# Start-up of the graph kernel: signalling of the cleared adjacency sections, padding of the bitonic sort, and early initialisation of its buffers

A Trainium2 kernel in raw Bass, reviewed for correctness before it was run.

## The reference

~~~python
import numpy as np
import jax
import jax.numpy as jnp
def _softmax(x, axis=-1):
    return jax.nn.softmax(x, axis=axis)
def _gelu(x):
    return jax.nn.gelu(x, approximate=True)
def _silu(x):
    return jax.nn.silu(x)
def _sigmoid(x):
    return jax.nn.sigmoid(x)
def _layernorm(x, axis=-1, eps=1e-05):
    m = jnp.mean(x, axis=axis, keepdims=True)
    v = jnp.var(x, axis=axis, keepdims=True)
    return (x - m) / jnp.sqrt(v + eps)
def _scatter_add(tgt, idx, src, axis=0):
    return tgt.at[idx].add(src)
def _segment_sum(src, seg, n):
    return jax.ops.segment_sum(src, seg, n)
kernel_name = 'mk_gnn_resnorm_d4_gnn_r16_58fa3b'
def setup_inputs(seed: int=0):
    np.random.seed(seed)
    _w = jnp.asarray
    def _rec_inputs():
        import jax
        import jax.numpy as jnp
        _gk = jax.random.key(seed)
        x = -0.0003713 + 1 * jax.random.normal(jax.random.fold_in(_gk, 1), (6250, 128), jnp.float32)
        src = jax.random.randint(jax.random.fold_in(_gk, 2), (100000,), 0, 6250, jnp.int32)
        dst = jax.random.randint(jax.random.fold_in(_gk, 3), (100000,), 0, 6250, jnp.int32)
        _o = jnp.argsort(dst, stable=True)
        src = src[_o]
        dst = dst[_o]
        edge_weight = jax.random.uniform(jax.random.fold_in(_gk, 12), (100000,), jnp.float32, 0.0, 0.999999)
        return (x, src, dst, edge_weight)
    x, src, dst, edge_weight = _rec_inputs()
    def _L0_gnn_setup():
        import jax, jax.numpy as jnp
        import numpy as np
        N_NODES = 6250
        def _gcn_norm(edge_index, num_nodes):
            src, dst = (edge_index[0], edge_index[1])
            loop = jnp.arange(num_nodes, dtype=src.dtype)
            src = jnp.concatenate([src, loop])
            dst = jnp.concatenate([dst, loop])
            ones = jnp.ones(src.shape[0], dtype=jnp.float32)
            deg = jax.ops.segment_sum(ones, dst, num_segments=num_nodes)
            dinv = jnp.where(deg > 0, jax.lax.rsqrt(deg), 0.0)
            norm = dinv[src] * dinv[dst]
            return (src, dst, norm)
        def _gcn_layer(x, W, b, src, dst, norm, num_nodes):
            h = x @ W
            msg = h[src] * norm[:, None]
            out = jax.ops.segment_sum(msg, dst, num_segments=num_nodes)
            return out + b
        key = jax.random.key(seed)
        ks = jax.random.split(key, 5)
        F_in, H = (128, 128)
        x = jax.random.normal(ks[0], (N_NODES, F_in), dtype=jnp.float32)
        edge_index = jax.random.randint(ks[1], (2, 100000), 0, N_NODES, dtype=jnp.int64)
        s = 1.0 / np.sqrt(F_in)
        W1 = jax.random.normal(ks[2], (F_in, H), dtype=jnp.float32) * s
        W2 = jax.random.normal(ks[3], (H, H), dtype=jnp.float32) * s
        W3 = jax.random.normal(ks[4], (H, H), dtype=jnp.float32) * s
        b1 = jnp.zeros((H,), jnp.float32)
        b2 = jnp.zeros((H,), jnp.float32)
        b3 = jnp.zeros((H,), jnp.float32)
        return {'x': x, 'edge_index': edge_index, 'W1': W1, 'b1': b1, 'W2': W2, 'b2': b2, 'W3': W3, 'b3': b3}
    _L0_gnn_all = _L0_gnn_setup()
    _L0_gnn_in = {k: v for k, v in _L0_gnn_all.items() if k in ('W1', 'b1', 'W2', 'b2', 'W3', 'b3')}
    del _L0_gnn_all
    def _L1_gnn_setup():
        import jax, jax.numpy as jnp
        import numpy as np
        N, E = (3125, 100000)
        IN_CH, HEADS, OUT_PER_HEAD = (128, 4, 32)
        NEG_SLOPE = 0.2
        key = jax.random.key(seed)
        ks = jax.random.split(key, 10)
        HC = HEADS * OUT_PER_HEAD
        glorot = lambda k, shape: jax.random.uniform(k, shape, jnp.float32, -1.0, 1.0) * jnp.sqrt(6.0 / (shape[0] + shape[-1]))
        return {'x': jax.random.normal(ks[0], (N, IN_CH), jnp.float32), 'edge_index': jax.random.randint(ks[1], (2, E), 0, N), 'edge_weight': jax.random.uniform(ks[2], (E,), jnp.float32), 'Wl': glorot(ks[3], (IN_CH, HC)), 'bl': jnp.zeros((HC,), jnp.float32), 'Wr': glorot(ks[4], (IN_CH, HC)), 'br': jnp.zeros((HC,), jnp.float32), 'We': glorot(ks[5], (1, HC)), 'att': glorot(ks[6], (HEADS, OUT_PER_HEAD)), 'bias': jnp.zeros((HC,), jnp.float32)}
    _L1_gnn_all = _L1_gnn_setup()
    _L1_gnn_in = {k: v for k, v in _L1_gnn_all.items() if k in ('Wl', 'bl', 'Wr', 'br', 'We', 'att', 'bias')}
    del _L1_gnn_all
    def _L2_gnn_setup():
        import jax, jax.numpy as jnp
        import numpy as np
        N_NODES = 3125
        N_EDGES = 100000
        IN_DIM, HID_DIM, OUT_DIM = (128, 256, 128)
        def _sage_conv(x, src, dst, Wl, bl, Wr, n_nodes):
            agg = jax.ops.segment_sum(x[src], dst, num_segments=n_nodes)
            deg = jax.ops.segment_sum(jnp.ones_like(dst, dtype=x.dtype), dst, num_segments=n_nodes)
            mean = agg / jnp.maximum(deg, 1.0)[:, None]
            return mean @ Wl + bl + x @ Wr
        key = jax.random.key(seed)
        ks = jax.random.split(key, 8)
        x = jax.random.normal(ks[0], (N_NODES, IN_DIM), dtype=jnp.float32)
        edge_index = jax.random.randint(ks[1], (2, N_EDGES), 0, N_NODES, dtype=jnp.int64)
        s = 0.05
        Wl1 = jax.random.normal(ks[2], (IN_DIM, HID_DIM), dtype=jnp.float32) * s
        bl1 = jnp.zeros((HID_DIM,), dtype=jnp.float32)
        Wr1 = jax.random.normal(ks[3], (IN_DIM, HID_DIM), dtype=jnp.float32) * s
        Wl2 = jax.random.normal(ks[4], (HID_DIM, OUT_DIM), dtype=jnp.float32) * s
        bl2 = jnp.zeros((OUT_DIM,), dtype=jnp.float32)
        Wr2 = jax.random.normal(ks[5], (HID_DIM, OUT_DIM), dtype=jnp.float32) * s
        return {'x': x, 'edge_index': edge_index, 'Wl1': Wl1, 'bl1': bl1, 'Wr1': Wr1, 'Wl2': Wl2, 'bl2': bl2, 'Wr2': Wr2}
    _L2_gnn_all = _L2_gnn_setup()
    _L2_gnn_in = {k: v for k, v in _L2_gnn_all.items() if k in ('Wl1', 'bl1', 'Wr1', 'Wl2', 'bl2', 'Wr2')}
    del _L2_gnn_all
    def _L3_gnn_setup():
        import jax, jax.numpy as jnp
        import numpy as np
        N_NODES = 3125
        N_EDGES = 37500
        D = 128
        key = jax.random.key(seed)
        k1, k2, k3, k4, k5, k6 = jax.random.split(key, 6)
        x = jax.random.normal(k1, (N_NODES, D), dtype=jnp.float32)
        edge_index = jax.random.randint(k2, (2, N_EDGES), 0, N_NODES, dtype=jnp.int64)
        bound = 1.0 / np.sqrt(D)
        W1 = jax.random.uniform(k3, (D, D), minval=-bound, maxval=bound, dtype=jnp.float32)
        b1 = jax.random.uniform(k4, (D,), minval=-bound, maxval=bound, dtype=jnp.float32)
        W2 = jax.random.uniform(k5, (D, D), minval=-bound, maxval=bound, dtype=jnp.float32)
        b2 = jax.random.uniform(k6, (D,), minval=-bound, maxval=bound, dtype=jnp.float32)
        return {'x': x, 'edge_index': edge_index, 'W1': W1, 'b1': b1, 'W2': W2, 'b2': b2}
    _L3_gnn_all = _L3_gnn_setup()
    _L3_gnn_in = {k: v for k, v in _L3_gnn_all.items() if k in ('W1', 'b1', 'W2', 'b2')}
    del _L3_gnn_all
    return {'x': x, 'src': src, 'dst': dst, 'edge_weight': edge_weight, 'L0_gnn_W1': _L0_gnn_in['W1'], 'L0_gnn_b1': _L0_gnn_in['b1'], 'L0_gnn_W2': _L0_gnn_in['W2'], 'L0_gnn_b2': _L0_gnn_in['b2'], 'L0_gnn_W3': _L0_gnn_in['W3'], 'L0_gnn_b3': _L0_gnn_in['b3'], 'L1_gnn_Wl': _L1_gnn_in['Wl'], 'L1_gnn_bl': _L1_gnn_in['bl'], 'L1_gnn_Wr': _L1_gnn_in['Wr'], 'L1_gnn_br': _L1_gnn_in['br'], 'L1_gnn_We': _L1_gnn_in['We'], 'L1_gnn_att': _L1_gnn_in['att'], 'L1_gnn_bias': _L1_gnn_in['bias'], 'L2_gnn_Wl1': _L2_gnn_in['Wl1'], 'L2_gnn_bl1': _L2_gnn_in['bl1'], 'L2_gnn_Wr1': _L2_gnn_in['Wr1'], 'L2_gnn_Wl2': _L2_gnn_in['Wl2'], 'L2_gnn_bl2': _L2_gnn_in['bl2'], 'L2_gnn_Wr2': _L2_gnn_in['Wr2'], 'L3_gnn_W1': _L3_gnn_in['W1'], 'L3_gnn_b1': _L3_gnn_in['b1'], 'L3_gnn_W2': _L3_gnn_in['W2'], 'L3_gnn_b2': _L3_gnn_in['b2']}
def reference(x, src, dst, edge_weight, L0_gnn_W1, L0_gnn_b1, L0_gnn_W2, L0_gnn_b2, L0_gnn_W3, L0_gnn_b3, L1_gnn_Wl, L1_gnn_bl, L1_gnn_Wr, L1_gnn_br, L1_gnn_We, L1_gnn_att, L1_gnn_bias, L2_gnn_Wl1, L2_gnn_bl1, L2_gnn_Wr1, L2_gnn_Wl2, L2_gnn_bl2, L2_gnn_Wr2, L3_gnn_W1, L3_gnn_b1, L3_gnn_W2, L3_gnn_b2):
    import jax
    import jax.numpy as jnp
    def _L0_gnn_ref(x, edge_index, W1, b1, W2, b2, W3, b3):
        import jax, jax.numpy as jnp
        import numpy as np
        N_NODES = 6250
        def _gcn_norm(edge_index, num_nodes):
            src, dst = (edge_index[0], edge_index[1])
            loop = jnp.arange(num_nodes, dtype=src.dtype)
            src = jnp.concatenate([src, loop])
            dst = jnp.concatenate([dst, loop])
            ones = jnp.ones(src.shape[0], dtype=jnp.float32)
            deg = jax.ops.segment_sum(ones, dst, num_segments=num_nodes)
            dinv = jnp.where(deg > 0, jax.lax.rsqrt(deg), 0.0)
            norm = dinv[src] * dinv[dst]
            return (src, dst, norm)
        def _gcn_layer(x, W, b, src, dst, norm, num_nodes):
            h = x @ W
            msg = h[src] * norm[:, None]
            out = jax.ops.segment_sum(msg, dst, num_segments=num_nodes)
            return out + b
        num_nodes = x.shape[0]
        src, dst, norm = _gcn_norm(edge_index, num_nodes)
        h = _gcn_layer(x, W1, b1, src, dst, norm, num_nodes)
        h = jax.nn.relu(h)
        h = _gcn_layer(h, W2, b2, src, dst, norm, num_nodes)
        h = jax.nn.relu(h)
        h = _gcn_layer(h, W3, b3, src, dst, norm, num_nodes)
        return h
    def _L1_gnn_ref(x, edge_index, edge_weight, Wl, bl, Wr, br, We, att, bias):
        import jax, jax.numpy as jnp
        import numpy as np
        N, E = (3125, 100000)
        IN_CH, HEADS, OUT_PER_HEAD = (128, 4, 32)
        NEG_SLOPE = 0.2
        n = x.shape[0]
        H, C = att.shape
        src, dst = (edge_index[0], edge_index[1])
        loop_attr = jax.ops.segment_max(edge_weight, dst, num_segments=n)
        loop_attr = jnp.where(jnp.isfinite(loop_attr), loop_attr, 0.0)
        loop = jnp.arange(n)
        src_f = jnp.concatenate([src, loop])
        dst_f = jnp.concatenate([dst, loop])
        ea_f = jnp.concatenate([edge_weight, loop_attr])[:, None]
        x_l = (x @ Wl + bl).reshape(n, H, C)
        x_r = (x @ Wr + br).reshape(n, H, C)
        e = (ea_f @ We).reshape(-1, H, C)
        m = jax.nn.leaky_relu(x_l[src_f] + x_r[dst_f] + e, NEG_SLOPE)
        alpha = jnp.einsum('ehc,hc->eh', m, att)
        amax = jax.ops.segment_max(alpha, dst_f, num_segments=n)
        amax = jnp.where(jnp.isfinite(amax), amax, 0.0)
        aexp = jnp.exp(alpha - amax[dst_f])
        asum = jax.ops.segment_sum(aexp, dst_f, num_segments=n)
        alpha = aexp / (asum[dst_f] + 1e-16)
        out = jax.ops.segment_sum(x_l[src_f] * alpha[..., None], dst_f, num_segments=n)
        return out.reshape(n, H * C) + bias
    def _L2_gnn_ref(x, edge_index, Wl1, bl1, Wr1, Wl2, bl2, Wr2):
        import jax, jax.numpy as jnp
        import numpy as np
        N_NODES = 3125
        N_EDGES = 100000
        IN_DIM, HID_DIM, OUT_DIM = (128, 256, 128)
        def _sage_conv(x, src, dst, Wl, bl, Wr, n_nodes):
            agg = jax.ops.segment_sum(x[src], dst, num_segments=n_nodes)
            deg = jax.ops.segment_sum(jnp.ones_like(dst, dtype=x.dtype), dst, num_segments=n_nodes)
            mean = agg / jnp.maximum(deg, 1.0)[:, None]
            return mean @ Wl + bl + x @ Wr
        src, dst = (edge_index[0], edge_index[1])
        n = x.shape[0]
        h = _sage_conv(x, src, dst, Wl1, bl1, Wr1, n)
        h = jax.nn.relu(h)
        out = _sage_conv(h, src, dst, Wl2, bl2, Wr2, n)
        return out
    def _L3_gnn_ref(x, edge_index, W1, b1, W2, b2):
        import jax, jax.numpy as jnp
        import numpy as np
        N_NODES = 3125
        N_EDGES = 37500
        D = 128
        row, col = (edge_index[0], edge_index[1])
        n = x.shape[0]
        deg = jax.ops.segment_sum(jnp.ones(row.shape, dtype=x.dtype), row, num_segments=n)
        deg = jnp.maximum(deg, 1.0)[:, None]
        agg = jax.ops.segment_sum(x[col], row, num_segments=n)
        h = jax.nn.relu(agg / deg @ W1.T + b1)
        agg2 = jax.ops.segment_sum(h[col], row, num_segments=n)
        return jax.nn.relu(agg2 / deg @ W2.T + b2)
    edge_index = jnp.stack([src, dst])
    x = _layernorm(x + _L0_gnn_ref(x, edge_index, L0_gnn_W1, L0_gnn_b1, L0_gnn_W2, L0_gnn_b2, L0_gnn_W3, L0_gnn_b3), axis=-1)
    x = _layernorm(x + _L1_gnn_ref(x, edge_index, edge_weight, L1_gnn_Wl, L1_gnn_bl, L1_gnn_Wr, L1_gnn_br, L1_gnn_We, L1_gnn_att, L1_gnn_bias), axis=-1)
    x = _layernorm(x + _L2_gnn_ref(x, edge_index, L2_gnn_Wl1, L2_gnn_bl1, L2_gnn_Wr1, L2_gnn_Wl2, L2_gnn_bl2, L2_gnn_Wr2), axis=-1)
    x = _layernorm(x + _L3_gnn_ref(x, edge_index, L3_gnn_W1, L3_gnn_b1, L3_gnn_W2, L3_gnn_b2), axis=-1)
    return x
_drawn_inputs = setup_inputs
def setup_inputs(seed=0):
    import zlib
    import numpy as np
    out = dict(_drawn_inputs(seed))
    spreads = {'L0_gnn_b1': (0.0, 0.1),
     'L0_gnn_b2': (0.0, 0.1),
     'L0_gnn_b3': (0.0, 0.1),
     'L1_gnn_bl': (0.0, 0.1),
     'L1_gnn_br': (0.0, 0.632),
     'L1_gnn_bias': (0.0, 0.1),
     'L2_gnn_bl1': (0.0, 0.1),
     'L2_gnn_bl2': (0.0, 0.1)}
    factors = {'edge_weight': 5.317, 'L0_gnn_W1': 4.272, 'L1_gnn_We': 4.655, 'L3_gnn_b1': 3.666}
    for name, (base, spread) in spreads.items():
        noise = np.random.default_rng([zlib.crc32(name.encode()), seed]).standard_normal(out[name].shape)
        drawn = base * np.exp(spread * noise) if base else spread * noise
        out[name] = jnp.asarray(drawn.astype(out[name].dtype))
    for name, factor in factors.items():
        out[name] = (out[name] * factor).astype(out[name].dtype)
    return out
~~~

## The kernel before

This version passed the check below.

Parts that the change does not touch are left out, as marked.

~~~python
from contextlib import ExitStack
import concourse.bass as bass
from concourse import mybir
ALU = mybir.AluOpType
ACT = mybir.ActivationFunctionType
AX = mybir.AxisListType
F32 = mybir.dt.float32
I32 = mybir.dt.int32
U32 = mybir.dt.uint32
I16 = mybir.dt.int16
H16 = mybir.dt.float16
BF = mybir.dt.bfloat16
R32 = mybir.dt.float32r
P = 128
U = 8
RING = 4
EPS = 1e-5
FAR = 1 << 20
BIG = 1e30
FIRST = (13, 13, 12, 8, 4)
SWEEPS = (13, 13, 12, 12)
BACKS = (13, 12, 12, 12)
SPLIT = 6
MOST = 7
HALVES = 5
QUEUE = 5
TURN = 4
PIECE = 56
RECORD = PIECE + PIECE // 2
AHEAD = 4
WIDTH = 1024
def build(nc, x, src, dst, edge_weight, W1, b1, W2, b2, W3, b3, gWl, gbl, gWr, gbr, gWe, gatt, gbias,
          sWl1, sbl1, sWr1, sWl2, sbl2, sWr2, mW1, mb1, mW2, mb2, out):
    N, D = x.shape
    E = src.shape[0]
    H, HC = gatt.shape
    TILES = -(-N // P)
    CT = TILES + 1
    NC = CT * P
    CHUNKS = -(-E // P)
    VISITS = -(-(CHUNKS + TILES - 1) // (U * RING)) * U * RING
    GROUPS = VISITS // U
    ROUNDS = GROUPS // RING
    VT = -(-VISITS // P)
    COLS = -(-E // (P * 16)) * 16
    EPAD = COLS * P
    CH2 = EPAD // P
    NPAD = TILES * P
    NODES_LAST = N - (TILES - 1) * P
    TW = TILES * P
    VP = VT * P
    STEPS = COLS // U
    PIECES = COLS // PIECE
    HALF = COLS // 2
    DUMP = P * COLS
    ROWQ = NC // 256
    assert D == P and CH2 == COLS and CH2 >= CHUNKS and N + P - 1 <= NC and COLS <= WIDTH and STEPS % 2 == 0
    assert ROWQ * 256 == NC and DUMP % 256 == 0 and NPAD < 8191 and NC <= 8192 and COLS <= 2048
    assert sum(FIRST) == CT and sum(SWEEPS) == CT and sum(BACKS) == TILES and COLS % PIECE == 0 and PIECE % AHEAD == 0
    ctx = ExitStack()
    with ctx:
        def sb(name, shape, dt=F32):
            return ctx.enter_context(nc.sbuf_tensor(name, shape, dt))
        def pb(name, shape, dt=F32):
            return ctx.enter_context(nc.psum_tensor(name, shape, dt))
        def sem(name):
            return ctx.enter_context(nc.semaphore(name))
        def dram(name, shape, dt=F32):
            return nc.dram_tensor(name, shape, dt, kind="Internal").ap()
# ... lines 70 to 87 left out
        X = sb("X", [P, TILES, D])
        Z = sb("Z", [P, TILES, D])
        V = sb("V", [P, CT, D])
        EXT = H + H + 1
        GW = D + EXT
        ACROSS = U + 1
        EXT0 = -(-(TILES + ACROSS - 1) * GW // 64) * 64
        QB = 2 * 7 * P
        HALFAT = CT * 2 * P
        WIDEN = QUEUE * MOST * P
        BIGW = max(EXT0 + VISITS * EXT, 2 * TW, HALFAT + HALVES * SWEEPS[0] * P // 2)
        big_at = -(-nc.sbuf_base // 32) * 32
        big = sb("big", [P, BIGW])
        WORKW = max(WIDEN + 2 * QB, 4 * U * P + RING * U * GW)
# ... lines 102 to 115 left out
        W = sb("W", [P, 15, D])
# ... lines 117 to 150 left out
        s_none = sem("s_none")
        s_zero = [sem(f"s_zero{w}") for w in range(len(FIRST))]
        s_zeroed = sem("s_zeroed")
        s_scat = [sem(f"s_scat{j}") for j in range(AHEAD)]
        s_written = sem("s_written")
# ... lines 156 to 219 left out
        iota_i = Zi[:, 7 * COLS:7 * COLS + P]
        keys = [Vf[:, k * WIDTH:(k + 1) * WIDTH] for k in range(2)]
        same, onesw, alike, rowf = [Vf[:, 2 * WIDTH + 800 * k:2 * WIDTH + 800 * k + COLS + 1] for k in range(4)]
        firsts_i, upto, firsts_s = tzi[5][0:1, :], tz[6], tzi[6][0:1, :]
        rows = Vf[:, 0:3 * VP].rearrange("p (a g e) -> p g a e", a=3, g=VT)
# ... lines 225 to 239 left out
        OC = V
        qbuf = [work[:, WIDEN + j * QB:WIDEN + (j + 1) * QB].rearrange("p (a t n) -> p a t n", a=2, n=P) for j in range(2)]
        halves = big[:, HALFAT:HALFAT + HALVES * SWEEPS[0] * P // 2].bitcast(H16).rearrange("p (j c) -> p j c", j=HALVES)
        PARTS = ((0, TILES // 2 + 1), (TILES // 2 + 1, TILES))
        MOSTT = PARTS[0][1] * P
        turns = big[:, 0:RING * MOSTT // 2].bitcast(H16).rearrange("p (j c) -> p j c", j=RING)
        SAVED = 16 * (CT // 2) + 16
# ... lines 247 to 249 left out
        Y = big[:, TW:2 * TW].rearrange("p (t f) -> p t f", f=D)
# ... lines 251 to 282 left out
        BT = 7
        NB = TILES // BT
        assert NB * BT == TILES
        HC_N = -(-TW // 512)
        chunk_of_batch = lambda n: -(-(n + 1) * BT * P // 512) - 1
        HIDDEN = []
# ... lines 289 to 297 left out
        ORDER = ["ready", "broadcast A", "tvA", "relA", "idxA", "weights", "lanes", "degrees", "turn mW"]
        for k in range(3):
            ORDER += staggered(f"unmap {k}", f"gcn {k}")
        ORDER += [f"{name} {n}" for name in ("turn X1", "x_l", "x_r") for n in range(NB)]
        ORDER += ["rows of keys", "rows of weights"] + [f"rows of scores {h}" for h in range(H)]
        ORDER += [f"ends {q}" for q in range(5)] + [f"carries {q}" for q in range(3)]
        ORDER += ["lasts"] + [f"largest {c}" for c in range(C5)]
# ... lines 305 to 308 left out
        BATCH = {name: n for n, name in enumerate(ORDER)}
        GO = ["sources", "cells", "marks", "cuts", "firsts A", "cvA", "tvT A", "rows A", "lanes", "counted columns", "degrees",
# ... lines 311 to 313 left out
        UP = ["x1", "x_l", "x2", "x3", "h3", "x4"]
        TABLES = ["x_l", "x3", "h3"]
# ... lines 316 to 319 left out
        PASSES = 5
        SPLITS = [NB] * PASSES + [NB + 1] * 2
# ... lines 322 to 325 left out
        BACK = range(PASSES, PASSES + 2)
# ... lines 327 to 332 left out
        OTHER = PASSES - 1
# ... lines 334 to 359 left out
                skip_runtime_bounds_check_because="the row was made from sums that the shapes bound")[1]
        def bounded(engine, row, first, n, most):
            return nc.values_load_multi_w_load_instructions(row[0:1, bass.ds(first, n)], engines=[engine], min_val=0, max_val=most)[1]
        EDGES = 16 * 8
        CONSTS = 16
        SETTLED = 16 * COLS // AHEAD
        ADD0 = 4 * U
        FULL = E // COLS
        EVEN = FULL // 16 * 16
        def tail_row(engine, to, of, s):
            engine.dma_start(to[FULL:FULL + 1, 0:E - FULL * COLS],
                             of[FULL * COLS:E].rearrange("(p c) -> p c", p=1)).then_inc(s, 16)
        @block.sync
        def _(sp):
            sp.wait_ge(s_const, 3)
            for to, of in ((dst_far, dst), (src_far, src), (w_row, edge_weight)):
                for a, z in ((0, EVEN), (EVEN, FULL)):
                    sp.dma_start(to[a:z, :], of[a * COLS:z * COLS].rearrange("(p c) -> p c", c=COLS)).then_inc(s_edges, 16)
            sp.wait_ge(s_edges, EDGES)
            sp.wait_ge(s_tail, 16)
            sp.wait_ge(s_go, go("sources"))
            for to, of in ((edge_key, dst_far), (edge_oth, src_any), (edge_w, w_row)):
                sp.dma_start(to.rearrange("c e -> (c e)").rearrange("(p c) -> p c", c=COLS), of).then_inc(s_list, 16)
            sp.wait_ge(s_list, 48)
            with nc.allow_non_contiguous_dma(reason="the first key of each chunk"):
                sp.dma_start(firsts_i[:, 0:CH2], edge_key[:, 0:1].rearrange("c a -> a c")).then_inc(s_first, 16)
            sp.dma_start(X[:, 0:TILES - 1, :], x[0:(TILES - 1) * P, :].rearrange("(t p) f -> p t f", p=P)).then_inc(s_xin, 16)
            sp.dma_start(X[0:NODES_LAST, TILES - 1, :], x[(TILES - 1) * P:N, :]).then_inc(s_xin, 16)
            for k, w in enumerate((W1, W2, W3, gWl, gWr)):
                sp.dma_start(W[:, k, :], w).then_inc(s_w, 16)
            for k, w in ((5, sWl1), (7, sWr1)):
                sp.dma_start(W[:, k:k + 2, :], w.rearrange("f (a b) -> f a b", a=2)).then_inc(s_w, 16)
            for k, w in ((9, sWl2), (11, sWr2)):
                sp.dma_start(W[:, k:k + 2, :], w.rearrange("(a f) b -> f a b", a=2)).then_inc(s_w, 16)
            for k, w in ((13, mW1), (14, mW2)):
                sp.dma_start(W[:, k, :], w).then_inc(s_w, 16)
            for k, b in enumerate((b1, b2, b3, sbl2, mb1, mb2, gbl, gbr, gbias, gWe.rearrange("a b -> (a b)"), gatt.rearrange("a b -> (a b)"))):
                sp.dma_start(brow[:, k, :], b.rearrange("(a f) -> a f", a=1).to_broadcast([P, D])).then_inc(s_w, 16)
            with nc.allow_non_contiguous_dma(reason="256 numbers, one to a partition"):
                sp.dma_start(bcol[:, :], sbl1.rearrange("(a f) -> f a", a=2)).then_inc(s_w, 16)
            sp.wait_ge(s_go, go("tvT A"))
            for g in range(VT):
                for row in (tiles_row, slots_row):
                    sp.dma_start(row[:, g * P:(g + 1) * P], tvT[g:g + 1, :]).then_inc(s_tv, 16)
            sp.wait_ge(s_go, go("cuts"))
            written = bounded(mybir.EngineType.SP, ready_i, 0, len(FIRST) - 1, PIECES)
            def dense_strips(k, first=0, last=None):
                every = [(w, s) for w in range(len(sweeps_of(k))) for s in range(depth(k))]
                for w, s in every[first:last]:
                    if k == 0 and s == 0:
                        if w < len(FIRST) - 1:
                            sp.wait_ge(s_written, written[w])
                        else:
                            for j in range(AHEAD):
                                sp.wait_ge(s_scat[j], SETTLED)
                    m, tiles, c = strip_no(k, w, s), sweeps_of(k)[w], first_tile(k, w) * P
                    if m >= HALVES:
                        sp.wait_ge(s_widea, m - HALVES + 1)
                        sp.wait_ge(s_wided, m - HALVES + 1)
                    matrix = turned if k in BACK else adj
                    sp.dma_start(halves[:, m % HALVES, 0:tiles * P], matrix[s * P:(s + 1) * P, c:c + tiles * P]).then_inc(s_half[m % HALVES], 16)
            def rows_out(name, buf):
                k = TABLES.index(name)
                for n in range(NB):
                    sp.wait_ge(s_up, up(name, n))
                    sp.dma_start(tab[k][n * BT * P:(n + 1) * BT * P, :].rearrange("(t p) f -> p t f", p=P),
                                 buf[:, n * BT:(n + 1) * BT, :]).then_inc(s_tab if k == 0 else s_cols_in[n], 16)
            for k in range(3):
                dense_strips(k)
            rows_out("x_l", Z)
            sp.wait_ge(s_both, 1)
            sp.dma_start(ends_sum.rearrange("(t p) f -> p t f", p=P), sumT).then_inc(s_kept_sum, 16)
            sp.wait_ge(s_kept_sum, 16)
            for j in range(RING):
                sp.sem_inc(s_saved[j], 16)
            def save(i, j):
                a, z = PARTS[j % 2]
                sp.wait_ge(s_turn[j], i * 16 + 16)
                sp.dma_start(turned[bass.ds(i * (2 * P) + j // 2 * P, P), a * P:z * P], turns[:, j, 0:(z - a) * P]).then_inc(s_saved[j], 16)
            with sp.Fori(0, CT // 2) as i:
                for j in range(RING):
# ... lines 441 to 479 left out
        def _(pool):
# ... lines 481 to 503 left out
            def scatter(first, last):
                for b in range(first, last):
                    pool.wait_ge(s_queue[b % 2], 16 * (b // 2 + 1))
                    pool.wait_ge(s_zeroed, zeroed[b])
                    pool.sem_inc(s_pass, 1)
                    for u in range(PIECE):
                        n = b * PIECE + u
                        if n >= AHEAD:
                            pool.wait_ge(s_scat[n % AHEAD], 16 * (n // AHEAD))
                        if u == AHEAD:
                            if b:
                                pool.sem_inc(s_written, 1)
                            if b + 1 < PIECES:
                                fetch(b + 1)
# ... lines 518 to 527 left out
            for g in range(VT):
                for a, of in enumerate((edge_key, edge_oth, edge_w)):
                    to = rows if a == 2 else rowsi
                    pool.indirect_dma_start(to[:, g, a, :], None, of[:, :],
                                            bass.IndirectOffsetOnAxis(ap=cvi[:, g:g + 1].bitcast(U32), axis=0)).then_inc(s_rows, 16)
            scatter(1, PIECES)
            for j in range(AHEAD):
                pool.wait_ge(s_scat[j], SETTLED)
            pool.sem_inc(s_written, 1)
            with pool.Fori(0, ROUNDS) as i:
                for j in range(RING):
                    pool.wait_ge(s_staged, i * RING + (j + 1))
                    pool.sem_inc(s_pass, 1)
                    for u in range(U):
                        pool.indirect_dma_start(msg[:, j, u, :], None, tab[0][:, :],
# ... lines 543 to 570 left out
        def _(act):
# ... lines 572 to 574 left out
            def roots(m):
                for n in range(NB):
# ... lines 577 to 582 left out
                    act.activation(part, part, ACT.Sqrt, bias=epsb[:, :], scale=1.0 / D).then_inc(s_root, 1)
            def evacuate(name, to, n=7):
                b = BATCH[name]
                act.wait_ge(s_pe, b + 1)
                act.copy(to, pmv(b % 2, n)).then_inc(s_ev[b % 2], 1)
            def high(n, of, relu=False):
                tiles = split_tiles(n)
# ... lines 590 to 594 left out
            def widen(k, w, s):
# ... lines 596 to 599 left out
                a, z = of_scalar(k, w)
                to, of = wides[:, 2 * m % QUEUE, 0:(z - a) * P], halves[:, m % HALVES, a * P:z * P]
                if k in (OTHER - 1, OTHER):
                    act.activation(to, of, ACT.Copy, accum_out=degs[:, s, k - OTHER + 1, w:w + 1]).then_inc(s_widea, 1)
                else:
                    act.copy(to, of).then_inc(s_widea, 1)
            def flatten(k, w):
                act.wait_ge(s_used, 2 * strip_no(k, w, depth(k) - 1) + 1)
                for j, n in used_banks(k, w, 0):
                    a, z = bank_tiles(k, w)[j]
                    act.copy(Vf[:, (first_tile(k, w) + a) * P:(first_tile(k, w) + z) * P], banks[:, 4 * (w % 2) + j, 0:(z - a) * P]).then_inc(s_flata, n)
            def settle(k, w):
                for j, n in used_banks(k, w, 0):
                    tiles = turned_tiles(k, w, j)
                    act.wait_ge(s_over, 4 * sweep_no(k, w) + j + 1)
                    act.copy(Vf[:, tiles.start * P:tiles.stop * P], banks[:, 4 * (w % 2) + j, 0:len(tiles) * P]).then_inc(s_sumsa, n)
            def dense(k, begun, following):
                for w in range(len(sweeps_of(k))):
                    for s in range(depth(k)):
                        if k in BACK and w == 0 and s % BT == 0:
                            high_back(k, s // BT)
                        if not (begun and w == 0 and s == 0):
                            widen(k, w, s)
                        if w and s == 1:
                            flatten(k, w - 1)
                        if w and s == TURN + 2 and k not in BACK:
                            settle(k, w - 1)
                if following:
                    widen(k + 1, 0, 0)
                flatten(k, len(sweeps_of(k)) - 1)
                if k not in BACK:
                    settle(k, len(sweeps_of(k)) - 1)
            batch_of = lambda buf, n: buf[:, n * BT:(n + 1) * BT, :]
            act.wait_ge(s_const, 3)
            tail_row(act, dst_far, dst, s_edges)
            tail_row(act, w_row, edge_weight, s_edges)
            act.wait_ge(s_first, 16)
            act.wait_ge(s_none, 1)
            def clear_section(w):
                c, n = sum(FIRST[:w]) * P, FIRST[w] * P
                for t in range(TILES):
                    act.dma_start(adj[t * P:(t + 1) * P, c:c + n], none16[:, 0:n]).then_inc(s_zero[w], 16)
            clear_section(0)
            clear_section(1)
            for w in range(len(FIRST)):
                act.wait_ge(s_zero[w], 16 * TILES)
                act.sem_inc(s_zeroed, 1)
                if w + 2 < len(FIRST):
                    clear_section(w + 2)
            root("degrees", dinv[:, :])
            for n in range(NB):
                act.wait_ge(s_src, n + 1)
                high(n, Z)
            for k in range(3):
                dense(k, k > 0, k < 2)
                evacuate(f"unmap {k} 0", batch_of(V, 0))
                evacuate(f"unmap {k} 1", batch_of(V, 1))
                for n in range(NB):
                    if k < 2:
                        act.wait_ge(s_src, split_no(k + 1, n) + 1)
                        high(n, Z, True)
                    if n + 2 < NB:
                        evacuate(f"unmap {k} {n + 2}", batch_of(V, n + 2))
            roots(0)
            for n in range(NB):
                evacuate(f"turn X1 {n}", batch_of(Y, n))
            act.wait_ge(s_tab, stored("x_l"))
            with act.Fori(0, ROUNDS) as i:
                for j in range(RING):
                    act.wait_ge(s_add, i * (RING * U) + (U * (j - RING + 1) + ADD0))
                    act.copy(stage[:, j * U:(j + 1) * U], idxA[:, bass.ds(i * (RING * U) + j * U, U)]).then_inc(s_staged, 1)
                    act.wait_ge(s_oT, i * RING + (j + 1))
                    act.copy(diag[:, j % 2, :, :], pm[:, j % 2, :].rearrange("p (u f) -> p u f", f=P)).then_inc(s_oTc, 1)
            act.wait_ge(s_go, go("shifted"))
            act.activation(ext[:, :, 0:H], ext[:, :, 0:H], ACT.Exp).then_inc(s_exp, 1)
            with act.Fori(0, ROUNDS) as i:
                for j in range(RING):
                    act.wait_ge(s_sum, i * RING + (j + 1))
                    act.copy(gslots[j % 2], zeros[:, 0:1].rearrange("p (a b) -> p a b", b=1).to_broadcast([P, 3, 3 * GW])).then_inc(s_clear, 1)
            act.wait_ge(s_go, go("self shifted"))
            act.activation(c12, c12, ACT.Exp).then_inc(s_exp, 1)
            roots(1)
            for n in range(NB):
                act.wait_ge(s_up, up("x2", n))
                high(n, X)
            for n in range(NB):
                evacuate(f"turn X {n}", batch_of(Z, n))
# ... lines 687 to 707 left out
        def _(pe):
            pe.sem_inc(s_mm, RING)
            pe.sem_inc(s_cmm, 2)
            pe.wait_ge(s_const, CONSTS)
            def room(b):
# ... lines 713 to 837 left out
            for n in range(NB):
                product(f"x_r {n}", n, lambda t: [(Y[:, t, :], W[:, 4, :])])
            quiet("rows of keys")
            with pe.Fori(0, ROUNDS) as i:
                for j in range(RING):
# ... lines 843 to 852 left out
            pe.wait_ge(s_add, U * GROUPS + ADD0)
            turn("rows of keys", [relA[:, g * P:(g + 1) * P] for g in range(VT)])
            turn("rows of weights", [wA[:, g * P:(g + 1) * P] for g in range(VT)])
            for h in range(H):
# ... lines 857 to 907 left out
                dense(PASSES + r, f"mean {r} 0")
                for n in range(NB):
                    product(f"mean {r} {n}", n, lambda t: [(V[:, t, :], W[:, 13 + r, :])])
        @block.vector
        def _(dve):
            n_chain = [0]
            n_go = [0]
            def link(ins):
                n_chain[0] += 1
                ins.then_inc(s_chain, 1)
                dve.wait_ge(s_chain, n_chain[0])
            def reached(name):
                n_go[0] += 1
                assert go(name) == n_go[0], name
                dve.sem_inc(s_go, 1)
            n_up = [0]
            def arose(name, n):
                n_up[0] += 1
                assert up(name, n) == n_up[0], name
                dve.sem_inc(s_up, 1)
            def wide(a, n=D):
                return a.rearrange("p (t o) -> p t o", o=1).to_broadcast([P, a.shape[1], n])
            def over(a, n=TILES):
                return a.rearrange("p (o f) -> p o f", o=1).to_broadcast([P, n, a.shape[1]])
            def evac(name, of):
                b = BATCH[name]
                dve.wait_ge(s_pe, b + 1)
                of(pmv(b % 2))
                dve.sem_inc(s_ev[b % 2], 1)
            def evacs(name, of):
                for n in range(NB):
                    evac(f"{name} {n}", lambda s: of(n, s))
            batch_of = lambda buf, n: buf[:, n * BT:(n + 1) * BT, :]
            dve.sem_inc(s_add, ADD0)
            dve.sem_inc(s_sum, 2)
            dve.memset(work[:, 2048:2048 + NC // 2], 0.0).then_inc(s_none, 1)
            dve.wait_ge(s_const, CONSTS)
            link(dve.tensor_copy(iota_f[:, :], iota_i))
            link(dve.tensor_copy(vcol[:, :], vcol_i[:, :]))
            link(dve.tensor_copy(iota8, iota_f[:, :].rearrange("p (n o) -> p n o", o=1).to_broadcast([P, P, U])))
            dve.wait_ge(s_edges, EDGES)
            dve.wait_ge(s_tail, 16)
            col, coli, part_i, part_f, slo_i = tz[0], tzi[1], tzi[2], tz[3], tzi[4]
            link(dve.tensor_scalar(col, dst_far, pcol[:, 0:1], float(NC - 1), ALU.add, ALU.min))
            link(dve.tensor_copy(coli, col))
            link(dve.tensor_copy(part_f, src_far))
            link(dve.tensor_scalar(src_any, part_f, float(N - 1), None, ALU.min))
            reached("sources")
            link(dve.tensor_scalar(part_i, coli, 7, None, ALU.logical_shift_right))
            link(dve.tensor_copy(chi, part_i))
            link(dve.tensor_copy(last_col, col[:, COLS - 1:COLS]))
            link(dve.memset(unit16[:, :], 1.0))
            link(dve.tensor_scalar(part_i, coli, P - 1, None, ALU.bitwise_and))
            link(dve.tensor_copy(clo, part_i))
            link(dve.tensor_scalar(src_far, src_far, 8191, None, ALU.min))
            link(dve.tensor_scalar(part_f, col, float(1 << 17), None, ALU.add))
            link(dve.tensor_copy(part_i, part_f))
            link(dve.tensor_scalar(part_i, part_i, 13, None, ALU.logical_shift_left))
            link(dve.tensor_tensor(keys[0][:, 0:COLS].bitcast(I32), part_i, src_far, ALU.bitwise_or))
            link(dve.memset(keys[0][:, COLS:WIDTH], BIG))
            def exchange(of, to, k, mirrored):
                a, b = [t.rearrange("p (n h k) -> p n h k", h=2, k=k) for t in (of, to)]
                turn = slice(None, None, -1) if mirrored else slice(None)
                dve.tensor_tensor(b[:, :, 0, :], a[:, :, 0, :], a[:, :, 1, turn], ALU.min).then_inc(s_sort, 1)
                dve.tensor_tensor(b[:, :, 1, turn], a[:, :, 0, :], a[:, :, 1, turn], ALU.max).then_inc(s_sort, 1)
            step = 0
            for merge in range(WIDTH.bit_length() - 1):
                for level in range(merge, -1, -1):
                    dve.wait_ge(s_sort, 2 * step)
                    exchange(keys[step % 2], keys[1 - step % 2], 1 << level, level == merge)
                    step += 1
            dve.wait_ge(s_sort, 2 * step)
            ordered = keys[step % 2]
            in_order = ordered.bitcast(I32)[:, 0:COLS]
            link(dve.memset(same, 0.0))
            link(dve.tensor_tensor(same[:, 1:COLS], ordered[:, 1:COLS], ordered[:, 0:COLS - 1], ALU.is_equal))
            link(dve.tensor_tensor_scan(alike[:, 0:COLS][:, ::-1], same[:, 1:COLS + 1][:, ::-1], onesw[:, 0:COLS], 0.0, ALU.mult, ALU.add))
            counts = records.bitcast(H16).rearrange("p (b n) -> p b n", n=2 * RECORD)[:, :, 2 * PIECE:2 * RECORD]
            link(dve.tensor_copy(counts, pieces(alike[:, 0:COLS])))
            link(dve.tensor_scalar(part_i, in_order, 8191, None, ALU.bitwise_and))
            link(dve.tensor_copy(part_f, part_i))
            link(dve.scalar_tensor_tensor(out=same[:, 0:COLS], in0=part_f, scalar=float(NPAD) - 0.5, in1=same[:, 0:COLS], op0=ALU.is_gt, op1=ALU.max))
            link(dve.tensor_scalar(part_i, in_order, 21, None, ALU.logical_shift_right))
            link(dve.tensor_scalar(part_i, part_i, 31, None, ALU.bitwise_and))
            link(dve.tensor_copy(rowf[:, 0:COLS], part_i))
            link(dve.scalar_tensor_tensor(out=part_f, in0=part_f, scalar=float(ROWQ), in1=rowf[:, 0:COLS], op0=ALU.mult, op1=ALU.add))
            link(dve.tensor_scalar(part_f, part_f, float(DUMP // 256), None, ALU.add))
            link(dve.tensor_copy(slo_i, part_f))
            link(dve.tensor_scalar(slo_i, slo_i, 8, None, ALU.logical_shift_left))
            link(dve.tensor_scalar(part_i, in_order, 13, None, ALU.logical_shift_right))
            link(dve.tensor_scalar(part_i, part_i, 255, None, ALU.bitwise_and))
            link(dve.tensor_tensor(cell_i, pieces(slo_i), pieces(part_i), ALU.bitwise_or))
            link(dve.copy_predicated(cell_i, pieces(same[:, 0:COLS].bitcast(I32)), pieces(dump_i)))
            reached("cells")
            for w in range(len(FIRST) - 1):
                link(dve.tensor_scalar(part_f, col, float(sum(FIRST[:w + 1]) * P), None, ALU.is_lt))
                link(dve.tensor_reduce(cuts[:, w:w + 1], part_f, AX.X, ALU.add))
            reached("marks")
            many = len(FIRST) - 1
            begun = cut_at[0:1, 0:many * PIECES].rearrange("p (w b) -> p w b", w=many)
            def ready(s):
                sums = s.rearrange("p t f -> p (t f)")[0:1, 0:many]
                link(dve.tensor_scalar(ahead[0:1, 0:PIECES], iota_f[0:1, 0:PIECES], float(P * PIECE), None, ALU.mult))
                link(dve.tensor_tensor(begun, ahead[0:1, 0:PIECES].rearrange("p (o b) -> p o b", o=1).to_broadcast([1, many, PIECES]),
                                       sums.rearrange("p (w o) -> p w o", o=1).to_broadcast([1, many, PIECES]), ALU.is_lt))
                link(dve.tensor_reduce(cut_no[0:1, 0:many], begun, AX.X, ALU.add))
                needed = cut_b[0:1, 0:many * PIECES].rearrange("p (b w) -> p b w", w=many)
                link(dve.tensor_scalar(ahead_b[0:1, 0:PIECES], ahead[0:1, 0:PIECES], float(P * PIECE), None, ALU.add))
                link(dve.tensor_tensor(needed, sums.rearrange("p (o w) -> p o w", o=1).to_broadcast([1, PIECES, many]),
                                       ahead_b[0:1, 0:PIECES].rearrange("p (b o) -> p b o", o=1).to_broadcast([1, PIECES, many]), ALU.is_lt))
                link(dve.tensor_reduce(need_b[0:1, 0:PIECES], needed, AX.X, ALU.add))
                link(dve.tensor_scalar(ready_i[0:1, many:many + PIECES], need_b[0:1, 0:PIECES], 1.0, None, ALU.add))
                link(dve.tensor_scalar(ready_i[0:1, 0:many], cut_no[0:1, 0:many], 1.0, None, ALU.max))
            evac("ready", ready)
            reached("cuts")
# ... lines 1023 to 1029 left out
            for g in range(VT):
                link(dve.tensor_scalar(upto[:, 0:CHUNKS - 1], pm[:, b % 2, 1:CHUNKS], vcol[:, g:g + 1], None, ALU.is_le))
                link(dve.tensor_reduce(cv[:, g:g + 1], upto[:, 0:CHUNKS - 1], AX.X, ALU.add))
            dve.sem_inc(s_ev[b % 2], 1)
            link(dve.tensor_copy(cvi, cv))
            link(dve.tensor_tensor(tv, vcol[:, :], cv, ALU.subtract))
# ... lines 1036 to 1053 left out
            by_visit = lambda a: a[:, :].rearrange("p (g v) -> p g v", g=VT)
            for name, to in (("relA", relA), ("idxA", idxA), ("weights", wA)):
                evac(name, lambda s: link(dve.tensor_copy(by_visit(to), s)))
            past = cut_at[:, 0:CT]
            link(dve.tensor_scalar(past, iota_f[:, 0:CT], -float(P), last_col, ALU.mult, ALU.add))
# ... lines 1059 to 1081 left out
            link(dve.tensor_scalar(hasin[:, :], deg, 1.0, None, ALU.min))
            dve.sem_inc(s_ev[b % 2], 1)
            link(dve.reciprocal(degin[:, :], degin[:, :]))
            reached("degrees")
# ... lines 1086 to 1095 left out
            def second(k, n, of, floor=False):
                tiles = split_tiles(n)
                dve.wait_ge(s_hi, split_no(k, n) + 1)
                to, high = rows2[:, tiles, D:2 * D], rows2[:, tiles, 0:D]
                if floor:
                    last = dve.scalar_tensor_tensor(out=to, in0=of[:, tiles, :], scalar=0.0, in1=high, op0=ALU.max, op1=ALU.subtract)
                else:
                    last = dve.tensor_tensor(to, of[:, tiles, :], high, ALU.subtract)
                last.then_inc(s_hp, 1)
            def widen(k, w, s):
# ... lines 1106 to 1146 left out
            def layer_norm(m, name, rows_of_batch=None):
                tiles = lambda a, n: a[:, n * BT:(n + 1) * BT]
                for n in range(NB):
# ... lines 1150 to 1153 left out
                    link(dve.tensor_scalar(minus_mean, minus_mean, -1.0 / D, None, ALU.mult))
                    dve.sem_inc(s_mean, 1)
                for n in range(NB):
                    dve.wait_ge(s_root, 1 + m * NB + n + 1)
# ... lines 1158 to 1175 left out
            for n in range(NB + 1):
                if n < NB:
                    link(dve.tensor_tensor(batch_of(Z, n), batch_of(X, n), wide(dinv[:, n * BT:(n + 1) * BT]), ALU.mult))
                    dve.sem_inc(s_src, 1)
                if n:
                    second(0, n - 1, Z)
            dve.wait_ge(s_zeroed, len(FIRST))
            for k in range(3):
                def begin_sums(n):
# ... lines 1185 to 1195 left out
                if k < 2:
                    for n in range(NB + 1):
                        if n < NB:
                            gcn(n)
                            dve.sem_inc(s_src, 1)
                        if n:
                            second(k + 1, n - 1, Z, True)
# ... lines 1203 to 1217 left out
            with dve.Fori(0, ROUNDS) as i:
                for j in range(RING):
# ... lines 1220 to 1236 left out
                    dve.wait_ge(s_store[j], i * 16 + 16)
                    dve.sem_inc(s_add, U)
            dve.wait_ge(s_add, U * GROUPS + ADD0)
            def masks(s):
# ... lines 1241 to 1243 left out
                link(dve.tensor_scalar(keyR, keyR, -1.0, None, ALU.add))
                link(dve.tensor_scalar(tmpR, tmpR, -1.0, BIG, ALU.add, ALU.mult))
            evac("rows of keys", masks)
            link(dve.memset(penF, -BIG))
            link(dve.memset(penB, -BIG))
            link(dve.memset(A5[:, :, VT - 1, :], -BIG))
            link(dve.tensor_tensor(penF[:, :, 1:P], keyR[:, :, 1:P], keyR[:, :, 0:P - 1], ALU.is_equal))
            link(dve.tensor_scalar(penF[:, :, 1:P], penF[:, :, 1:P], -1.0, BIG, ALU.add, ALU.mult))
            link(dve.tensor_copy(penB[:, :, 0:P - 1], penF[:, :, 1:P]))
            link(dve.tensor_reduce(ends[:, 4, :, 0:1].rearrange("p g a -> p (g a)"), penF[:, :, 1:P], AX.X, ALU.min))
            evac("rows of weights", lambda s: link(dve.tensor_tensor(A5[:, H, :, :], s, tmpR, ALU.add)))
            VL = VISITS - (VT - 1) * P
# ... lines 1256 to 1265 left out
            for c in range(C5):
                link(dve.tensor_tensor_scan(flat(F5[:, c, :, :]), flat(penF), flat(A5[:, c, :, :]), -BIG, ALU.add, ALU.max))
                link(dve.tensor_tensor_scan(flat(A5[:, c, :, :])[:, ::-1], flat(penB)[:, ::-1], flat(F5[:, c, :, :])[:, ::-1], -BIG, ALU.add, ALU.max))
            bc = lambda a: a.to_broadcast([P, VT, C5])
            link(dve.tensor_copy(ends[:, 4, :, 1:C5], ends[:, 4, :, 0:1].to_broadcast([P, VT, C5 - 1])))
# ... lines 1271 to 1275 left out
            for q in range(5):
                b = BATCH[f"ends {q}"]
                dve.wait_ge(s_pe, b + 1)
                link(dve.tensor_copy(rowbuf[q], pm[0:C5, b % 2, 0:VP]))
                dve.sem_inc(s_ev[b % 2], 1)
            rF, rB, rfirst, rlast, rwhole, rlink = rowbuf
            link(dve.memset(rlink[:, 0:1], -BIG))
            link(dve.tensor_tensor(rlink[:, 1:VP], rfirst[:, 1:VP], rlast[:, 0:VP - 1], ALU.is_equal))
            link(dve.tensor_scalar(rlink[:, 1:VP], rlink[:, 1:VP], -1.0, BIG, ALU.add, ALU.mult))
            link(dve.tensor_tensor(rfirst, rlink, rwhole, ALU.add))
            link(dve.memset(rlast[:, VP - 1:VP], -BIG))
            link(dve.tensor_tensor(rlast[:, 0:VP - 1], rlink[:, 1:VP], rwhole[:, 0:VP - 1], ALU.add))
            link(dve.tensor_tensor_scan(rF, rfirst, rF, -BIG, ALU.add, ALU.max))
            link(dve.tensor_tensor_scan(rB[:, ::-1], rlast[:, ::-1], rB[:, ::-1], -BIG, ALU.add, ALU.max))
            cF, cB, cL = crow
            for c in (cF[:, 0:1], cB[:, VP - 1:VP], cL[:, VP - 1:VP]):
                link(dve.memset(c, -BIG))
            link(dve.tensor_tensor(cF[:, 1:VP], rF[:, 0:VP - 1], rlink[:, 1:VP], ALU.add))
            link(dve.tensor_tensor(cB[:, 0:VP - 1], rB[:, 1:VP], rlink[:, 1:VP], ALU.add))
# ... lines 1295 to 1299 left out
            for q, end in ((0, 0), (1, P - 1)):
                link(dve.tensor_tensor(tmpR, keyR, keyR[:, :, end:end + 1].to_broadcast([P, VT, P]), ALU.is_equal))
                link(dve.tensor_scalar(tmpR, tmpR, -1.0, BIG, ALU.add, ALU.mult))
                for c in range(C5):
                    for g in range(VT):
# ... lines 1305 to 1341 left out
            sum_round(ROUNDS - 1, True)
            dve.sem_inc(s_oh, 1)
            dve.wait_ge(s_sum, GROUPS + 2)
            aG = accG.rearrange("p (t a) -> p t a", a=GW)
# ... lines 1346 to 1353 left out
            link(dve.tensor_reduce(a_self, heads(selfT), AX.X, ALU.add))
            link(dve.tensor_scalar(hasin[:, :], hasin[:, :], -1.0, BIG, ALU.add, ALU.mult))
            link(dve.tensor_tensor(m_in, aG[:, :, D + H:D + 2 * H], wide(hasin[:, :], H), ALU.add))
            link(dve.tensor_tensor(m_all, m_in, a_self, ALU.max))
# ... lines 1358 to 1381 left out
            for n in range(NB):
                evac(f"p {n}", lambda s: link(dve.tensor_copy(batch_of(V, n), s)))
                dve.sem_inc(s_src, 1)
            evacs("q", lambda n, s: link(dve.tensor_tensor(batch_of(Z, n), s, over(brow[:, 3, :], BT), ALU.add)))
            for n in range(NB):
# ... lines 1387 to 1418 left out
_INS = ["x", "src", "dst", "edge_weight", "L0_gnn_W1", "L0_gnn_b1", "L0_gnn_W2", "L0_gnn_b2", "L0_gnn_W3", "L0_gnn_b3",
# ... lines 1420 to 1422 left out
def kernel(**inputs):
# ... lines 1424 to 1429 left out
    for name in _INS:
        a = _np.ascontiguousarray(inputs[name])
        arrays[f"in_{name}_dram"] = a
        args.append(nc.dram_tensor(f"in_{name}_dram", a.shape, _mybir.dt.from_np(a.dtype), kind="ExternalInput").ap())
    shape = inputs["x"].shape
    args.append(nc.dram_tensor("out_0_dram", shape, _mybir.dt.float32, kind="ExternalOutput").ap())
# ... lines 1436 to 1439 left out
~~~

## The change

The change shortens the path to the first scatter into the adjacency matrix. SP announces the first cleared section as soon as its stores land, since ACT is still busy issuing further clears; ACT announces the other four. The constant parts of the sort buffers and of `same` are filled while the edge loads are in flight. Each sort step then covers only the blocks that hold real keys, because the padding already holds `BIG` in both buffers.

~~~diff
--- before.py
+++ after.py
@@ -396,8 +396,10 @@
             for k, b in enumerate((b1, b2, b3, sbl2, mb1, mb2, gbl, gbr, gbias, gWe.rearrange("a b -> (a b)"), gatt.rearrange("a b -> (a b)"))):
                 sp.dma_start(brow[:, k, :], b.rearrange("(a f) -> a f", a=1).to_broadcast([P, D])).then_inc(s_w, 16)
             with nc.allow_non_contiguous_dma(reason="256 numbers, one to a partition"):
                 sp.dma_start(bcol[:, :], sbl1.rearrange("(a f) -> f a", a=2)).then_inc(s_w, 16)
+            sp.wait_ge(s_zero[0], 16 * TILES)
+            sp.sem_inc(s_zeroed, 1)
             sp.wait_ge(s_go, go("tvT A"))
             for g in range(VT):
                 for row in (tiles_row, slots_row):
                     sp.dma_start(row[:, g * P:(g + 1) * P], tvT[g:g + 1, :]).then_inc(s_tv, 16)
@@ -642,9 +644,10 @@
             clear_section(0)
             clear_section(1)
             for w in range(len(FIRST)):
                 act.wait_ge(s_zero[w], 16 * TILES)
-                act.sem_inc(s_zeroed, 1)
+                if w:
+                    act.sem_inc(s_zeroed, 1)
                 if w + 2 < len(FIRST):
                     clear_section(w + 2)
             root("degrees", dinv[:, :])
             for n in range(NB):
@@ -944,8 +947,12 @@
             dve.wait_ge(s_const, CONSTS)
             link(dve.tensor_copy(iota_f[:, :], iota_i))
             link(dve.tensor_copy(vcol[:, :], vcol_i[:, :]))
             link(dve.tensor_copy(iota8, iota_f[:, :].rearrange("p (n o) -> p n o", o=1).to_broadcast([P, P, U])))
+            for k in range(2):
+                link(dve.memset(keys[k][:, COLS:WIDTH], BIG))
+            link(dve.memset(same[:, 0:1], 0.0))
+            link(dve.memset(same[:, COLS:COLS + 1], 0.0))
             dve.wait_ge(s_edges, EDGES)
             dve.wait_ge(s_tail, 16)
             col, coli, part_i, part_f, slo_i = tz[0], tzi[1], tzi[2], tz[3], tzi[4]
             link(dve.tensor_scalar(col, dst_far, pcol[:, 0:1], float(NC - 1), ALU.add, ALU.min))
@@ -963,11 +970,11 @@
             link(dve.tensor_scalar(part_f, col, float(1 << 17), None, ALU.add))
             link(dve.tensor_copy(part_i, part_f))
             link(dve.tensor_scalar(part_i, part_i, 13, None, ALU.logical_shift_left))
             link(dve.tensor_tensor(keys[0][:, 0:COLS].bitcast(I32), part_i, src_far, ALU.bitwise_or))
-            link(dve.memset(keys[0][:, COLS:WIDTH], BIG))
             def exchange(of, to, k, mirrored):
-                a, b = [t.rearrange("p (n h k) -> p n h k", h=2, k=k) for t in (of, to)]
+                used = -(-COLS // (2 * k)) * 2 * k
+                a, b = [t[:, 0:used].rearrange("p (n h k) -> p n h k", h=2, k=k) for t in (of, to)]
                 turn = slice(None, None, -1) if mirrored else slice(None)
                 dve.tensor_tensor(b[:, :, 0, :], a[:, :, 0, :], a[:, :, 1, turn], ALU.min).then_inc(s_sort, 1)
                 dve.tensor_tensor(b[:, :, 1, turn], a[:, :, 0, :], a[:, :, 1, turn], ALU.max).then_inc(s_sort, 1)
             step = 0
@@ -978,9 +985,8 @@
                     step += 1
             dve.wait_ge(s_sort, 2 * step)
             ordered = keys[step % 2]
             in_order = ordered.bitcast(I32)[:, 0:COLS]
-            link(dve.memset(same, 0.0))
             link(dve.tensor_tensor(same[:, 1:COLS], ordered[:, 1:COLS], ordered[:, 0:COLS - 1], ALU.is_equal))
             link(dve.tensor_tensor_scan(alike[:, 0:COLS][:, ::-1], same[:, 1:COLS + 1][:, ::-1], onesw[:, 0:COLS], 0.0, ALU.mult, ALU.add))
             counts = records.bitcast(H16).rearrange("p (b n) -> p b n", n=2 * RECORD)[:, :, 2 * PIECE:2 * RECORD]
             link(dve.tensor_copy(counts, pieces(alike[:, 0:COLS])))
~~~

## The check

The check is the build for the chip, then a run in the instruction-level simulator with its race detector on. The run must end, and the outputs must be finite and agree with the reference within bounds. The ways it can end:

A. it passes
B. a data race: two accesses to the same memory (SBUF, PSUM or DRAM) that nothing orders, a PSUM bank conflict among them
C. a semaphore race: a wait that different increments can meet, or an increment or clear that is not ordered with a wait and can change what the wait sees
D. deadlock or hang: instructions wait on each other for ever, whether the build finds the cycle, the simulator stops, or the run times out
E. NaN or inf turns up in an output or on the way
F. wrong values: finite, but they differ from the reference by more than the check allows
G. a read of memory that was never written or still holds another tile's data, or an access out of bounds
H. the build refuses the kernel: no space, an operand or instruction that the hardware rules do not allow, or a check of the builder such as low-precision accumulation
I. the chip stops the program with an error

## The review, before the run

**Sort, `exchange`.** COLS = 784 and WIDTH = 1024. `used` is 784 for k = 1 to 8, then 800, 832 and 896 for k = 16, 32 and 64, and 1024 for k of 128 and above.

Every comparator, mirrored or not, writes the minimum to the lower index. A partner at or past column 784 holds `BIG`, so the lower element stays and the padding stays `BIG`.

A short step leaves `b[:, used:WIDTH]` unwritten. Both buffers had `keys[k][:, COLS:WIDTH]` set beforehand, so a later wide step reads defined, correct values. `keys[1][:, 0:COLS]` is written by the first step before it is read. Steps are still separated by `dve.wait_ge(s_sort, 2 * step)`, with two increments per step. Safe.

**`same`.** It has 785 columns. The comparison writes 1 to 783, and the two new memsets cover 0 and 784. The reversed scan reads `same[:, 1:COLS + 1]`, all of it defined. Columns 2048 to 2832 of `Vf` overlap neither `keys` (up to 2047) nor `onesw` (from 2848). Safe.

**Early memsets.** They follow `dve.wait_ge(s_const, CONSTS)` and are linked. They now run during the edge loads, so they would race if `src_far` or another load target were an alias of those `Vf` columns. The visible aliases (`tz`, `iota_i`) lie in Z. The definitions of the edge buffers are not shown, which leaves a small risk.

**Deadlock.** SP now waits for `s_zero[0]` to reach 16 * 49 = 784. ACT's `clear_section(0)` needs `s_const`, `s_first` and `s_none`. SP issues the `s_first` load well before the new wait, and the other two come from elsewhere. DVE reaches "tvT A" without `s_zeroed`. No cycle is visible.

**Counts of `s_zeroed`.** One increment from SP and four from ACT make 5. DVE's `dve.wait_ge(s_zeroed, len(FIRST))` needs all of them, so it is unambiguous.

**Partial waits on `s_zeroed`.** This is the place to trust least. `pool.wait_ge(s_zeroed, zeroed[b])` takes thresholds of 1 to 5 made in `ready`. A piece holds 128 * 56 = 7168 edges. The first section spans 13 * 128 = 1664 nodes, roughly 26600 edges, so the first pieces wait for 1 and later ones for 2 and more.

Before the change all five increments came from ACT in program order, so value n always named the same increment. Now the first comes from SP, after `sp.wait_ge(s_zero[0], 16 * TILES)`. ACT's increment for w = 1 comes after ACT's own waits on `s_zero[0]` and `s_zero[1]`. Nothing makes ACT wait for SP's increment, nor SP's increment precede ACT's. SP also has a long list of loads to issue first.

The wait for 1 can therefore be met by SP's increment or by ACT's. The wait for 2 can be met by SP plus ACT's w = 1, or by ACT's w = 1 and w = 2 alone.

The data would be right in each case. ACT waits for section 0 before announcing section 1, so n increments from any mix mean that at least sections 0 to n - 1 are clear. Wrong values or a scatter into an uncleared section are therefore not expected. In the likely timing SP also comes first.

A race detector that judges by ordering, not by observed time, still sees two unordered increments on one semaphore below intermediate waits. Elsewhere the visible code avoids this. It keeps pairs such as `s_widea` and `s_wided`. It waits for the full total on `s_edges`, which SP and ACT both raise. On `s_ev`, shared by ACT and DVE, PE's `room(b)` appears to order the batches. No such ordering exists here.

**Other users.** `s_zero[0]` now has two waiters, both at its full total. The Trainium skill's DMA page says only the full count shows that all data has landed, and 784 is the full count.

Chances: A 0.23, B 0.05, C 0.64, D 0.02, E 0.01, F 0.02, G 0.02, H 0.01, I 0.00.

Forecast: C.

## The result

The version failed with a semaphore race.

~~~text
SemaphoreRace: Pool (I-4879) waits for semaphore $125 s_zeroed >= 1, which can be met by SP (I-95) (incremented it to 1) and also by Activation (I-8815) (incremented it to 2), Activation (I-8866) (incremented it to 3): on hardware the wait may pass after either.
~~~

## The repair

A later version passed the same check. Against the failing version:

~~~diff
--- before.py
+++ after.py
@@ -397,18 +397,21 @@
                 sp.dma_start(brow[:, k, :], b.rearrange("(a f) -> a f", a=1).to_broadcast([P, D])).then_inc(s_w, 16)
             with nc.allow_non_contiguous_dma(reason="256 numbers, one to a partition"):
                 sp.dma_start(bcol[:, :], sbl1.rearrange("(a f) -> f a", a=2)).then_inc(s_w, 16)
             sp.wait_ge(s_zero[0], 16 * TILES)
             sp.sem_inc(s_zeroed, 1)
             sp.wait_ge(s_go, go("tvT A"))
             for g in range(VT):
                 for row in (tiles_row, slots_row):
                     sp.dma_start(row[:, g * P:(g + 1) * P], tvT[g:g + 1, :]).then_inc(s_tv, 16)
+            for w in range(1, len(FIRST)):
+                sp.wait_ge(s_zero[w], 16 * TILES)
+                sp.sem_inc(s_zeroed, 1)
             sp.wait_ge(s_go, go("cuts"))
             written = bounded(mybir.EngineType.SP, ready_i, 0, len(FIRST) - 1, PIECES)
             def dense_strips(k, first=0, last=None):
                 every = [(w, s) for w in range(len(sweeps_of(k))) for s in range(depth(k))]
                 for w, s in every[first:last]:
                     if k == 0 and s == 0:
                         if w < len(FIRST) - 1:
                             sp.wait_ge(s_written, written[w])
                         else:
@@ -639,20 +642,18 @@
             act.wait_ge(s_none, 1)
             def clear_section(w):
                 c, n = sum(FIRST[:w]) * P, FIRST[w] * P
                 for t in range(TILES):
                     act.dma_start(adj[t * P:(t + 1) * P, c:c + n], none16[:, 0:n]).then_inc(s_zero[w], 16)
             clear_section(0)
             clear_section(1)
             for w in range(len(FIRST)):
                 act.wait_ge(s_zero[w], 16 * TILES)
-                if w:
-                    act.sem_inc(s_zeroed, 1)
                 if w + 2 < len(FIRST):
                     clear_section(w + 2)
             root("degrees", dinv[:, :])
             for n in range(NB):
                 act.wait_ge(s_src, n + 1)
                 high(n, Z)
             for k in range(3):
                 dense(k, k > 0, k < 2)
                 evacuate(f"unmap {k} 0", batch_of(V, 0))
~~~

## Which parts matter

Each of these was run through the same check:

- only the part of the repair at lines 406 to 406 (from `sp.wait_ge(s_go, go("cuts"))`) of the failing version: failed with a semaphore race, as before
- only the part of the repair at lines 648 to 649 (from `if w:`) of the failing version: deadlocked ("DeadlockException: Deadlock detected! / simulate(): machine quiescent with 43 timeline(s) still parked — deadlock: /   core 0 I-14199: parked on DeviceAcquire { device: Engine { engine: PE, component: WAIT_STAGE }, role: OTHER, parts: DeviceParts { mask: 65535, mode: 0 } }")

## Why

**The fault.** In the failing version two engines raise `s_zeroed`, and Pool waits for values below the total. SP raises it once, after `sp.wait_ge(s_zero[0], 16 * TILES)`. ACT raises it four times, under `if w:`, after its own waits on `s_zero[w]`.

Each engine's increments are ordered among themselves by program order. Nothing orders SP's increment against ACT's. ACT waits only on `s_zero` there, and SP's `sp.wait_ge(s_zero[0], 16 * TILES)` shows of ACT only that it has issued section 0's clears.

**How the message arises.** Pool's waiter in the printed code is `pool.wait_ge(s_zeroed, zeroed[b])`, whose threshold is computed from the edge counts. The reported wait is for 1.

In the simulated run SP came first and brought the value to 1. ACT's increments for w = 1 and w = 2 then brought it to 2 and 3. Had SP been late, ACT's w = 1 increment would have made the value 1 and met the same wait. The tool says this: "on hardware the wait may pass after either".

The instruction numbers fit. TILES is 49, and between the w = 1 and w = 2 increments the code issues 49 stores of `clear_section(3)` and one wait. The second increment thus comes 51 places after the first, which is the distance from I-8815 to I-8866.

Before the change ACT made all five increments, so the n-th was always the same instruction.

**The repair.** It has two parts, and the runs show that neither is enough alone.

- The SP loop `for w in range(1, len(FIRST)):` alone still fails with a semaphore race. ACT's four increments remain, so nine come from two unordered engines. By the code this mix is worse than before: three increments could be SP's for w = 0 and 1 plus ACT's for w = 1, with section 2 not yet announced.
- Removing ACT's `if w:` increment alone deadlocks. SP's single increment is the only one left in the printed code. Pool, at its later scatter waits for 2 or more, and DVE, at `dve.wait_ge(s_zeroed, len(FIRST))`, wait for increments that no engine has left to make. SP comes later to its `s_written` waits, and Pool raises `s_written` only past its own waits. The PE instruction that the tool prints as parked is taken here to be downstream of this; the printed code does not identify it.

Together they put all five increments on SP in program order, so value n again comes from one particular instruction. That removes the ambiguity itself and does not merely hide it. SP's new waits cannot close a cycle with ACT's clears, because ACT's loop waits only on `s_zero`, and SP issues the `s_first` load, which ACT awaits before that loop, ahead of these waits.

**Unrelated lines.** The `used` narrowing in `exchange` and the early memsets of `keys` and `same` stay in the passing version.

**Not settled.** The report lists ACT's increments to 2 and 3 but not those to 4 and 5, and the reason is not shown. Which piece `b` the reported wait belongs to is not shown either. Giving ACT all five increments again, with the sort changes kept, should also work; not run.

## On a chip

By the printed code the failing version would probably not scatter into an uncleared section on a chip: ACT waits for sections 0 to w before its increment for w, so any n increments from the two engines mean that at least sections 0 to n - 1 are clear. Each of those waits is for the full count, which the Trainium skill's page on DMA bandwidth and descriptors gives as the sign that all data has landed. The checker objects to the ambiguity of the wait, and no run on a chip is shown.

## The review in hindsight

The review was right. The deciding step was to ask, for a wait below the total, which increments could meet it: "Nothing makes ACT wait for SP's increment, nor SP's increment precede ACT's." From there it concluded that "The wait for 1 can therefore be met by SP's increment or by ACT's", which is what the tool reported.

It also kept two questions apart. It found that "n increments from any mix mean that at least sections 0 to n - 1 are clear", and did not let that harmless outcome, or the expected timing with SP first, count as a reason to pass. It separated the wait for `len(FIRST)`, which needs every increment and is unambiguous, from Pool's partial waits.

Its clearance of the sort and of `same` is borne out: both stay unchanged in the version that passed.

## What to carry to other kernels

When a change moves one of several increments of a semaphore to another engine, look at every wait on it that is smaller than the total. Unless something orders the two engines' increments, a partial wait may be met by either; here the race detector refused such a wait, although by the code the data would have been right. The repair that passed here put all the increments behind partial thresholds on one engine in program order, each after a wait for the full count of what it announces; increments that DMA completions make are not put in order by the engine that issues the DMAs. When moving them, add on the new engine and remove on the old one together: here the addition alone still raced and the removal alone deadlocked.
